# A change to a kernel

A Trainium2 kernel in raw Bass. Each change is traced through the code before it is run; then its result is given, and at the end why.

## The inputs

The reference program's inputs, by name, type and shape:

~~~text
x: float32 [8, 128, 512]
ctx_4096: float32 [8, 128, 512]
g_xattn: float32 [2]
g_ffn: float32 [2]
L0_xattn_Wq: float32 [512, 4096]
L0_xattn_Wk: float32 [512, 1024]
L0_xattn_Wv: float32 [512, 1024]
L0_xattn_Wo: float32 [4096, 512]
L0_xattn_q_norm_w: float32 [128]
L0_xattn_k_norm_w: float32 [128]
L0_ffn_w_gate: float32 [1376, 512]
L0_ffn_w_up: float32 [1376, 512]
L0_ffn_w_down: float32 [512, 1376]
L1_ffn_router_w: float32 [512, 16]
L1_ffn_router_b: float32 [16]
L1_ffn_router_bias: float32 [16]
L1_ffn_ew1: float32 [16, 512, 128]
L1_ffn_eb1: float32 [16, 128]
L1_ffn_ew2: float32 [16, 512, 128]
L1_ffn_eb2: float32 [16, 128]
L1_ffn_ew3: float32 [16, 128, 512]
L1_ffn_eb3: float32 [16, 512]
L1_ffn_sw1: float32 [512, 256]
L1_ffn_sb1: float32 [256]
L1_ffn_sw2: float32 [512, 256]
L1_ffn_sb2: float32 [256]
L1_ffn_sw3: float32 [256, 512]
L1_ffn_sb3: float32 [512]
~~~

## The kernel

This version passes the check below. Parts that the changes do not touch are left out, as marked.

~~~python
from contextlib import ExitStack
import concourse.bass as bass
from concourse import mybir
F32 = mybir.dt.float32
F32R = mybir.dt.float32r
ALU = mybir.AluOpType
ACT = mybir.ActivationFunctionType
AX = mybir.AxisListType
BF16 = mybir.dt.bfloat16
I32 = mybir.dt.int32
I8 = mybir.dt.int8
U32 = mybir.dt.uint32
P = 128
D = 512
KC = D // P
NB = 8
G = 8
R = 4
PAIRS = NB // 2
# ... lines 20 to 27 left out
E = 16
EG = 4
TOP = 2
SHARED = 2
BLOCKS = NB * TOP
TILES = BLOCKS + E - 1
TL = 32
# ... lines 35 to 37 left out
CTX_SCALE = float(P) ** -0.5
# ... lines 39 to 44 stand in the diff
        def sb(name, shape, dt=F32):
            return top.enter_context(nc.sbuf_tensor(name, shape, dt))
        def sem(name):
            return top.enter_context(nc.semaphore(name))
        x_sb = sb("x_sb", [P, NB, D])
        ident = sb("ident", [P, P])
# ... lines 51 to 55 left out
        ln_mv = [sb(f"ln_mv{i}", [P, NB, 2]) for i in range(2)]
# ... lines 57 to 59 left out
        router_wr = sb("router_wr", [P, KC, E])
        router_wh = sb("router_wh", [P, KC, E], F32R)
# ... lines 62 to 67 left out
        pos_row = sb("pos_row", [P, P])
# ... lines 69 to 76 left out
        sel = sb("sel", [P, P])
        sel_t = sb("sel_t", [P, TL + 2], F32R)
# ... lines 79 to 81 left out
        place_id = sb("place_id", [P, TOP * NB])
        start = nc.sbuf_base
        at = [start]
        def put(name, shape, dt=F32):
            size = 4
            for n in shape[1:]:
                size *= n
            t = nc.alloc_sbuf_tensor_at(name, shape, dt, offset=at[0])
            at[0] += -(-size // 32) * 32
            return t
# ... lines 92 to 117 left out
        here = at[0]
        ctx_raw = put("ctx_raw", [P, KC, NB * P])
        at[0] = here
# ... lines 121 to 124 left out
        at[0] = start
# ... lines 126 to 139 left out
        tr_end, at[0] = at[0], tr_at
        twice = put("twice", [P, 2, 2 * D], I32)
        whole = put("whole", [P, 2, 2 * D], I8)
        at[0] = tr_end
        stage_at = at[0]
        at[0] = stage_at - NB * P * 4
        gate_t = put("gate_t", [P, NB * P], F32R)
        at[0] = gu_at
        s_raw = put("s_raw", [P, SHARED, EW])
        at[0] = gu_at - 2 * EW * 4
        weights_at = at[0]
        y_back = put("y_back", [P, NB, TOP * D])
        at[0] = stage_at
# ... lines 153 to 168 stand in the diff
        at[0] += 2 * D * 4 + 2 * D * 4
        bias_t = put("bias_t", [P, EW // 2], F32R)
        inner_at = at[0]
        expert_0_at = inner_at + SHARED * 2 * D * 4
        at[0] = start
        x_cols = put("x_cols", [P, BLOCKS * D])
        at[0] = start + 8 * D * 4
        s_rows = put("s_rows", [P, 4, D])
        moved = [(expert_0_at - weights_at) // 4, (expert_1_at - weights_at) // 4]
        at[0] = weights_at
        weights = put("weights", [P, max(moved) + EW])
        at[0] = inner_at
        iq = put("iq", [P, CH, NB * P], F32R)
        silu_gate = put("silu_gate", [P, 2, D])
        at[0] = inner_at
        at[0] = gu_at + SHARED * EW * 4
        e12_hi = put("e12_hi", [P, 2, 2 * KC, P], F32R)
        e12_lo = put("e12_lo", [P, 2, 2 * KC, P], F32R)
        at[0] = inner_at + 2 * SHARED * 2 * D * 4
# ... lines 188 to 190 left out
        e_h = put("e_h", [P, 2, D])
        h_hi = put("h_hi", [P, SHARED, 2, D], F32R)
        h_lo = put("h_lo", [P, SHARED, 2, D], F32R)
        logits_t = put("logits_t", [E, 2, 4 * P])
        here = at[0]
        at[0] = inner_at
        block_w = put("block_w", [P, 2, 2 * D])
        at[0] = inner_at + 2 * SHARED * 2 * D * 4
        y_rows = put("y_rows", [P, 2, D])
        at[0] = e_h_at + 2 * D * 4
        diagonal = put("diagonal", [P, len(PE_TILES) * TOP, P])
        at[0] = here
        r_score, r_masked, r_work, r_rest, r_both, slot = (
            put(n, [P, NB, E]) for n in ("r_score", "r_masked", "r_work", "r_rest", "r_both", "slot"))
        here = at[0]
# ... lines 206 to 223 stand in the diff
        g_silu = put("g_silu", [P, 2, P])
        g_ht = put("g_ht", [P, 2, P])
        bank = [top.enter_context(nc.psum_tensor(f"bank{i}", [P, 512], F32)) for i in range(8)]
        ln_rows = [first_rows, moe_rows]
# ... lines 228 to 235 left out
        x_loaded = [sem(f"x_loaded{i}") for i in range(PAIRS)]
# ... lines 237 to 240 left out
        ctx_loaded = [sem(f"ctx_loaded{i}") for i in range(PAIRS)]
# ... lines 242 to 247 left out
        ln_transposed = [sem(f"ln_transposed{i}") for i in range(2)]
        ln_hi_ready = [sem(f"ln_hi_ready{i}") for i in range(2)]
        ln_lo_ready = [sem(f"ln_lo_ready{i}") for i in range(2)]
# ... lines 251 to 272 left out
        s_loaded = sem("s_loaded")
# ... lines 274 to 282 stand in the diff
        x_rows_turned, x_cols_ready = sem("x_rows_turned"), sem("x_cols_ready")
        g_done, g_silu_ready, g_ht_ready = sem("g_done"), sem("g_silu_ready"), sem("g_ht_ready")
        block_w_ready = sem("block_w_ready")
# ... lines 286 to 292 stand in the diff
        wd_hi_ready = sem("wd_hi_ready")
# ... lines 294 to 306 left out
        context_done = sem("context_done")
# ... lines 308 to 315 stand in the diff
        e_lo_ready = sem("e_lo_ready")
# ... lines 317 to 319 left out
        h_hi_ready = sem("h_hi_ready")
        h_lo_ready = sem("h_lo_ready")
# ... lines 322 to 334 stand in the diff
            return eng.matmul(out_ap, a_hi, b_hi, start=False, stop=stop)
        def ln_bank(s, i):
            if s == 0 and NB // 2 <= i < NB:
                return bank[i - 2]
            return bank[6 + i % 2] if s == 0 and NB <= i < 2 * NB else bank[2 * s + i % 2]
        shared_order = ((0, 0), (1, 0), (0, 1), (1, 1))
# ... lines 341 to 366 left out
        def _(sp):
# ... lines 368 to 373 left out
            def load_group(g):
                first = isinstance(g, int)
# ... lines 376 to 436 left out
            def load_weights(first, last):
                for e in range(first, last):
                    at_w = moved[e] if e < 2 else e * EW
                    sp.dma_start(weights[:, at_w:at_w + EW], r_w[e, :, :]).then_inc(weights_loaded, 16)
# ... lines 441 to 449 left out
            load_weights(0, 1)
            load_weights(7, 14)
            sp.wait_ge(x2_ready, 2 * NB)
# ... lines 453 to 469 stand in the diff
            sp.wait_ge(stored, 16 * NB)
        @block.gpsimd
        def _(pool):
            pool.memset(ident[:, :], 0.0).then_inc(consts_ready, 1)
# ... lines 474 to 479 left out
            def routing_maps():
# ... lines 481 to 490 left out
                pool.memset(first_step[:, E:E + 1], float(TL)).then_inc(maps_ready, 1)
# ... lines 492 to 494 left out
                pool.memset(sel[:, :], 0.0).then_inc(maps_ready, 1)
# ... lines 496 to 571 left out
            def gu_low(c, j, width):
                pool.wait_ge(gu_hi_ready, c + 1)
                pool.tensor_tensor(gu_lo[:, j, :, :, 0:width].rearrange("p a c n -> p (a c) n"),
                                   gu_raw[:, j, :, :, 0:width].rearrange("p a c n -> p (a c) n"),
                                   gu_hi[:, j, :, :, 0:width].bitcast(F32).rearrange("p a c n -> p (a c) n"),
                                   ALU.subtract).then_inc(gu_lo_ready, 1)
            def wd_low(c, j, width):
                pool.wait_ge(wd_hi_ready, c + 1)
                dst = bass.ds(c, 1)
                pool.tensor_tensor(wd_lo[0:width, dst, :].rearrange("p a n -> p (a n)"), wd_raw[0:width, j, :],
                                   wd_hi[0:width, dst, :].rearrange("p a n -> p (a n)").bitcast(F32),
                                   ALU.subtract).then_inc(wd_lo_ready, 1)
# ... lines 584 to 591 left out
            for t in range(3, NB):
# ... lines 593 to 601 stand in the diff
                                   e12_hi[:, e, :, :].bitcast(F32).rearrange("p c n -> p (c n)"),
                                   ALU.subtract).then_inc(e_lo_ready, 1)
            def outer_low(e):
                pool.wait_ge(e_hi_ready, SHARED + e + 1)
                pool.tensor_tensor(e3_lo[:, e, :], s_raw[:, e, 2 * D:EW], e3_hi[:, e, :].bitcast(F32),
                                   ALU.subtract).then_inc(e_lo_ready, 1)
# ... lines 608 to 615 left out
            def hidden_low(n):
                pool.wait_ge(h_hi_ready, n + 1)
                e, half = shared_order[n]
                pool.tensor_tensor(h_lo[:, e, half, :], e_h[:, n % 2, :], h_hi[:, e, half, :].bitcast(F32),
                                   ALU.subtract).then_inc(h_lo_ready, 1)
# ... lines 621 to 623 left out
            pool.wait_ge(ln_transposed[0], 3 * NB)
            pool.memset(first_rows[:, :, :], 0.0).then_inc(gate_step, 1)
# ... lines 626 to 632 stand in the diff
            pool.wait_ge(gate_step, 4)
# ... lines 634 to 643 stand in the diff
                    .then_inc(x_rows_loaded[j % 4], 16)
            def scatter(j):
                pool.wait_ge(y_rows_ready, j + 1)
                pool.indirect_dma_start(y_dram[:, :], bass.IndirectOffsetOnAxis(ap=place_i[:, j:j + 1], axis=0),
                                        y_rows[:, j % 2, :], None, bounds_check=TOP * NB * P - 1, oob_is_err=False)\
                    .then_inc(y_stored[j % 2], 16)
            for j in range(4):
                gather(j)
            pool.wait_ge(tokens_ready, 2)
# ... lines 653 to 658 left out
        def _(act):
            def ln_high(i, dst, s=0):
                act.wait_ge(ln_transposed[s], i + 1)
                act.activation(dst, ln_bank(s, i)[:, :].rearrange("p (c n) -> p c n", c=KC), ACT.Copy)\
                   .then_inc(ln_hi_ready[s], 1)
            def wkv_high(g):
                act.wait_ge(wkv_loaded, g * 16 + 16)
                act.wait_ge(kv_done, g * (2 * PAIRS))
                act.activation(wkv_hi[:, :, :], wkv_raw[:, :, :], ACT.Copy).then_inc(wkv_hi_ready, 1)
            def wq_high(g):
                act.wait_ge(wq_loaded, g * 16 + 16)
                act.wait_ge(q_done, g * (2 * PAIRS))
                for h in range(R):
                    cols = slice(h * HD, h * HD + HD)
                    act.activation(wq_hi[:, :, cols], wq_raw[:, :, cols], ACT.Copy).then_inc(wq_hi_ready, 1)
            def wo_high(g):
                act.wait_ge(wo_loaded, g * 16 + 16)
                act.wait_ge(y_done, g * NB)
                for h in range(R):
                    act.activation(wo_hi[:, h, :], wo_raw[:, h, :], ACT.Copy).then_inc(wo_hi_ready, 1)
# ... lines 679 to 826 left out
            def outer_high(e):
                act.activation(e3_hi[:, e, :], s_raw[:, e, 2 * D:EW], ACT.Copy).then_inc(e_hi_ready, 1)
            def silu_of(n):
                e, half = shared_order[n]
                act.wait_ge(h_done, 2 * n + 1)
                if n >= 2:
                    act.wait_ge(h_lo_ready, n - 1)
                act.activation(e_h[:, n % 2, :], inner_bank(n, 0)[:, :], ACT.Silu, bias=b12[:, e, 0:1]).then_inc(silu_ready, 1)
            def hidden_high(n):
                e, half = shared_order[n]
                act.wait_ge(h_ready, n + 1)
                act.activation(h_hi[:, e, half, :], e_h[:, n % 2, :], ACT.Copy).then_inc(h_hi_ready, 1)
            def shared_rows(t):
                act.wait_ge(e_done, t + 1)
# ... lines 841 to 847 stand in the diff
# ... lines 848 to 859 left out
            def copy_logits(half):
                act.wait_ge(router_done, half + 1)
                act.activation(logits_t[:, half, :], route_bank[half][0:E, :], ACT.Copy).then_inc(logits_copied, 1)
            for s in range(NB + 3):
# ... lines 864 to 869 left out
# ... lines 870 to 876 stand in the diff
                        act.wait_ge(context_done, s - 1)
                    act.activation(sim[:, :], bank[6][:, 0:P], ACT.Exp, bias=sim_bias[:, :], scale=CTX_SCALE,
                                   accum_out=sim_sum[:, :]).then_inc(sim_exp, 1)
# ... lines 880 to 895 left out
            act.activation(gate_rows_of[:, :, 0:2, 0:E].bitcast(F32R),
                           gate_rows_of[:, :, 2, 0:E].unsqueeze(2).broadcast_to([P, NB, 2, E]), ACT.Copy)\
               .then_inc(gate_step, 1)
            hidden_high(2)
# ... lines 900 to 907 stand in the diff
# ... lines 908 to 910 left out
# ... lines 911 to 917 stand in the diff
# ... lines 918 to 924 left out
            def take_y(j):
                act.wait_ge(r_done, j + 1)
                if j >= 2:
                    act.wait_ge(y_stored[j % 2], 16 * (j // 2))
                act.activation(y_rows[:, j % 2, :], bank[6 + j % 2][:, :], ACT.Copy).then_inc(y_rows_ready, 1)
# ... lines 930 to 932 left out
            for j in range(TILES):
                if j + 1 < TILES:
                    routed_silu(j + 1)
# ... lines 936 to 941 stand in the diff
                act.wait_ge(sum_copied, n + 1)
                act.dma_start(out[t, :, :], x_sb[:, t, :]).then_inc(stored, 16)
        @block.vector
        def _(dve):
            def ln_stats_of(i, t, s=0):
                dve.bn_stats(ln_stats[s][:, i % NB, :], x_sb[:, t, :]).then_inc(ln_stat[s], 1)
                dve.wait_ge(ln_stat[s], 3 * i + 1)
                dve.bn_aggr(ln_mv[s][:, i % NB, :], ln_stats[s][:, i % NB, :]).then_inc(ln_stat[s], 1)
                dve.wait_ge(ln_stat[s], 3 * i + 2)
                dve.tensor_scalar(ln_var[s][:, i % NB, :], ln_mv[s][:, i % NB, 1:2], LN_EPS, None, ALU.add)\
# ... lines 952 to 962 stand in the diff
                dve.tensor_tensor(lo, ln_bank(s, i)[:, :].rearrange("p (c n) -> p c n", c=KC), hi.bitcast(F32),
                                  ALU.subtract).then_inc(ln_lo_ready[s], 1)
# ... lines 965 to 970 left out
            def k_norm(pair):
# ... lines 972 to 974 left out
                for i in range(4):
                    dve.tensor_tensor_reduce(k_junk[:, i, :], k_rows[:, i, :], k_rows[:, i, :], 1.0 / HD, 0.0, ALU.mult,
                                             ALU.add, k_ss[:, i:i + 1]).then_inc(k_ss_ready, 1)
                dve.wait_ge(k_ss_ready, pair * 4 + 4)
                dve.tensor_scalar(k_var[:, :], k_ss[:, :], RMS_EPS, None, ALU.add).then_inc(k_var_ready, 1)
# ... lines 980 to 1202 left out
            def step(ins):
                steps[0] += 1
                ins.then_inc(router_step, 1)
                dve.wait_ge(router_step, steps[0])
# ... lines 1207 to 1282 left out
            def router_choice():
                step(dve.tensor_scalar(r_low[:, :, :], r_above[:, :, :], EG_KEPT - 0.5, LOW, ALU.is_gt, ALU.mult))
                step(dve.tensor_tensor(by_group(r_masked), by_group(r_score), spread(r_low[:, :, :], E // EG), ALU.add))
                first_of_largest(r_masked[:, :, :], E, r_work[:, :, :], r_pick[:, 0, :, :], pick_order[:, 0:NB])
                step(dve.scalar_tensor_tensor(out=r_rest[:, :, :], in0=r_pick[:, 0, :, :], scalar=LOW,
# ... lines 1288 to 1299 stand in the diff
                                              in1=pos_row[:, 0:E], op0=ALU.min, op1=ALU.add))
                step(dve.tensor_scalar(sel_from[:, :], first_step[:, 0:E], token_id[:, 0:1], None, ALU.is_le))
                for col in (0, 32):
                    dve.scalar_tensor_tensor(out=sel[:, col:col + E], in0=first_step[:, 1:E + 1], scalar=token_id[:, 0:1],
                                             in1=sel_from[:, :], op0=ALU.is_gt, op1=ALU.mult).then_inc(sel_step, 1)
            def places():
                step(dve.tensor_tensor(slot[:, :, :], start_slot[:, :].unsqueeze(1).broadcast_to([P, NB, E]),
                                       bank[6][:, 0:NB * E].rearrange("p (t e) -> p t e", e=E), ALU.add))
                step(dve.tensor_tensor(r_mult[:, :, :, :], r_pick[:, :, :, :],
                                       slot[:, :, :].unsqueeze(1).broadcast_to([P, TOP, NB, E]), ALU.mult))
                step(dve.tensor_reduce(dest[:, :].rearrange("p (c t) -> p c t", c=TOP), r_mult[:, :, :, :], AX.X, ALU.add))
                step(dve.tensor_scalar(dest_block[:, :], dest[:, :], 0.5 - P / 2, 1.0 / P, ALU.add, ALU.mult))
# ... lines 1312 to 1348 stand in the diff
                step(dve.tensor_tensor(r_mult[:, :, :, :], r_pick[:, :, :, :],
                                       gates[:, :, :].unsqueeze(1).broadcast_to([P, TOP, NB, E]), ALU.mult))
                step(dve.tensor_reduce(slot_gates[:, :].rearrange("p (c t) -> p c t", c=TOP), r_mult[:, :, :, :], AX.X,
                                       ALU.add))
            def hidden(n):
                e, half = shared_order[n]
                dve.wait_ge(silu_ready, n + 1)
# ... lines 1356 to 1365 stand in the diff
            def routed_hidden(j):
# ... lines 1367 to 1369 left out
                dve.scalar_tensor_tensor(out=g_ht[:, j % 2, :], in0=bank[j % 2][:, P:2 * P], scalar=block_b[:, 1, j:j + 1],
                                         in1=g_silu[:, j % 2, :], op0=ALU.add, op1=ALU.mult).then_inc(g_ht_ready, 1)
            def take_weights(j):
# ... lines 1373 to 1378 left out
                at_w = dve.value_load(offset_i[0:1, j:j + 1], min_val=0, max_val=max(moved))
                dve.tensor_copy(block_w[:, j % 2, :], weights[:, bass.ds(at_w, 2 * D)]).then_inc(block_w_ready, 1)
            def take_biases():
                dve.wait_ge(tokens_done, 2)
                dve.wait_ge(h_lo_ready, 3)
                dve.tensor_copy(block_b[:, :, :].rearrange("p c n -> p (c n)"), bank[6][:, P:P + 2 * TL])\
                    .then_inc(offset_ready, 1)
            def gate_diagonals():
                dve.wait_ge(e_done, NB)
                for t in PE_TILES:
                    for c in range(TOP):
                        col = c * NB + t
                        dve.tensor_scalar(diagonal[:, PE_TILES.index(t) * TOP + c, :], ident[:, :],
# ... lines 1392 to 1399 stand in the diff
            take_logits(0)
# ... lines 1401 to 1403 left out
            router_groups()
# ... lines 1405 to 1419 stand in the diff
                routed_hidden(j)
                if j + 2 < TILES:
# ... lines 1422 to 1431 left out
        def _(pe):
            pe.wait_ge(consts_ready, 6)
# ... lines 1434 to 1440 stand in the diff
                half = i // 2
# ... lines 1442 to 1465 left out
            def kv_half(g, p, half):
                pair = g * PAIRS + p
                first = isinstance(pair, int) and pair == 0 and half == 0
                if half == 0:
                    if p == 0:
                        pe.wait_ge(wkv_lo_ready, 1 if first else 2 * g + 2)
# ... lines 1472 to 1664 left out
            def context(t):
# ... lines 1666 to 1669 left out
                pe.matmul(bank[7][:, :], sim[:, :], ctx_rows[:, t % 2, :], start=True, stop=True)\
# ... lines 1671 to 1677 stand in the diff
                    pe.wait_ge(silu_ready, 1)
# ... lines 1679 to 1689 left out
            def inner_part(n, i, chunks=range(KC)):
                e, half = shared_order[n]
                if i == 0 and 0 in chunks:
                    pe.wait_ge(e_lo_ready, e + 1)
                    if n >= 2:
                        pe.wait_ge(h_ready, n - 1)
                tok = slice(half * D, half * D + D)
                for k in chunks:
                    mm = three(pe, inner_bank(n, i)[:, :], e12_hi[:, e, i * KC + k, :], e12_lo[:, e, i * KC + k, :],
                               xt_hi[:, k, tok], xt_lo[:, k, tok], k == 0, k == KC - 1)
                if KC - 1 in chunks:
                    mm.then_inc(h_done, 1)
            def outer(t):
                half, tok = t // 4, slice(t % 4 * P, t % 4 * P + P)
                if t % 4 == 0:
                    pe.wait_ge(e_lo_ready, 2 * SHARED)
                    pe.wait_ge(h_lo_ready, 2 * half + 2)
# ... lines 1707 to 1713 stand in the diff
                if t < 2:
                    pe.wait_ge(gate_step, 8)
                pe.matmul(bank[4 + t % 2][:, :], gate_t[:, t * P:t * P + P], bias_t[:, 2 * P:EW // 2],
                          start=False, stop=True).then_inc(e_done, 1)
            def turn_gates():
# ... lines 1719 to 1721 left out
                for t in range(NB):
# ... lines 1723 to 1729 stand in the diff
                for back in range(1, NB + 1):
# ... lines 1731 to 1749 stand in the diff
                pe.matmul(bank[6][0:1, 0:TL], expert_at[0:E, :], sel_t[0:E, 0:TL].bitcast(F32), start=True,
                          stop=True)
                pe.matmul(bank[6][0:1, TL:2 * TL], block_at[0:E, 0:1], sel_t[0:E, 0:TL].bitcast(F32), start=True,
# ... lines 1753 to 1758 stand in the diff
                    pe.wait_ge(x_cols_ready, j - 1)
                else:
                    pe.wait_ge(h_ready, 2 * SHARED)
                for c in range(KC):
                    mm = pe.transpose(bank[2 + j % 2][:, c * P:c * P + P], x_rows[:, j % 4, c * P:c * P + P], ident[:, :])
                mm.then_inc(x_rows_turned, 1)
            def routed_inner(j):
                if j < BLOCKS:
# ... lines 1767 to 1791 left out
            for s in range(NB + 2):
# ... lines 1793 to 1810 left out
                if s == NB - 1:
                    pe.wait_ge(down_cut, 4 * (NB - 1) + 2)
                    inner_part(0, 0, range(0, 2))
                if s == NB:
# ... lines 1815 to 1838 stand in the diff
            pe.wait_ge(logits_ready, 2)
# ... lines 1840 to 1853 stand in the diff
            def load_offset(j):
                at_weights.append(pe.value_load(offset_i[0:1, j:j + 1], min_val=0, max_val=max(moved)))
                at_cols.append(pe.value_load(offset_i[0:1, TL + j:TL + j + 1], min_val=0, max_val=min(j, BLOCKS - 1) * D))
# ... lines 1857 to 1862 left out
            for j in range(TILES):
# ... lines 1864 to 1868 left out
                if j + 4 < TILES:
# ... lines 1870 to 1879 stand in the diff
                mm.then_inc(summed, 1)
def kernel(**inputs):
# ... lines 1882 to 1924 left out
    rows_dram = nc.dram_tensor("rows_dram", (NB * P, D), F32, kind="Internal").ap()
    y_dram = nc.dram_tensor("y_dram", (TOP * NB * P, D), F32, kind="Internal").ap()
    build(nc, rows_dram=rows_dram, y_dram=y_dram, out=out, **args)
    r = run_bass_kernel_spmd(nc, [arrays], core_ids=[0])
    return r.results[0]["out"]
~~~

## The check

Each version is built for the chip and then run in the instruction-level simulator with its race detector on. The run must end, and the outputs must be finite and agree with the reference within bounds. A version can fail by a data race, a semaphore race, a deadlock, NaN or inf, wrong values, a read of memory that it has not written, or a refusal by the build. The simulator fills memory that was never written with NaN and refuses most reads of bytes that still belong to an earlier tile.

## Change 1, to the kernel above

~~~diff
--- before.py
+++ after.py
@@ -39,6 +39,7 @@
 LOW = -3.0e38
 EG_KEPT = 2
 PE_TILES = (2, 5)
+LOADS = ((0, 1), (1, 1), (2, 2), (4, 2), (6, 1), (7, 1))
 def build(nc, x, ctx, ctx_t, g_xattn, g_ffn, wq, wkv, wo, q_w, k_w, w_gate, w_up, w_down, router_w, router_b,
           router_bias, s_w, s_b12, r_w, e_b, rows_dram, y_dram, out):
     with ExitStack() as top:
@@ -153,16 +154,12 @@
         ctx_rows = put("ctx_rows", [P, 2, D])
         ctx_cols = put("ctx_cols", [P, 2, KC, P])
         q3 = put("q3", [P, KC, P])
-        sim = put("sim", [P, P])
         rows_at = at[0]
         bias_raw = put("bias_raw", [P, EW // 2])
         at[0] = rows_at
-        moe_rows = put("moe_rows", [P, 2, D])
-        sim_max, sim_bias = put("sim_max", [P, 1]), put("sim_bias", [P, 1])
-        sim_sum, sim_inv = put("sim_sum", [P, 1]), put("sim_inv", [P, 1])
+        moe_rows = put("moe_rows", [P, 3, D])
         at[0] = stage_at
         at_pos = put("at_pos", [P, TOP * NB, P], F32R)
-        at_token = put("at_token", [P, TOP * NB, BLOCKS + TL], F32R)
         at[0] = stage_at
         x_rows = put("x_rows", [P, 4, D])
         expert_1_at = at[0]
@@ -206,18 +203,24 @@
         at[0] = here - 5 * NB * E * 4
         at_block = put("at_block", [P, TOP * NB, BLOCKS])
         at[0] = here
+        sim = put("sim", [P, P])
+        at[0] = here
         r_pick = put("r_pick", [P, TOP, NB, E])
         r_mult = put("r_mult", [P, TOP, NB, E])
         r_gmax, r_above, r_low = (put(n, [P, NB, EG]) for n in ("r_gmax", "r_above", "r_low"))
         r_over, r_same = (put(n, [P, NB, EG, EG]) for n in ("r_over", "r_same"))
         r_stat = put("r_stat", [P, NB])
         pick_order = put("pick_order", [P, TOP * NB])
+        sim_max, sim_bias = put("sim_max", [P, 1]), put("sim_bias", [P, 1])
+        sim_sum, sim_inv = put("sim_sum", [P, 1]), put("sim_inv", [P, 1])
+        at[0] -= 4 * 32
         start_slot, start_block, sel_from = (put(n, [P, E]) for n in ("start_slot", "start_block", "sel_from"))
         first_step = put("first_step", [P, E + 1])
         slots_before = put("slots_before", [P, E, E])
         dest, dest_block, dest_pos, dest_step = (put(n, [P, TOP * NB]) for n in ("dest", "dest_block", "dest_pos",
                                                                                  "dest_step"))
-        at[0] = expert_1_at + 4 * D * 2
+        at[0] = inner_at
+        at_token = put("at_token", [P, TOP * NB, BLOCKS + TL], F32R)
         at_step = put("at_step", [P, TOP * NB, TL])
         at[0] = e_h_at
         block_b = put("block_b", [P, 2, TL])
@@ -274,9 +277,9 @@
         weights_loaded = sem("weights_loaded")
         bias_step = sem("bias_step")
         diagonal_ready, summed, sum_copied = sem("diagonal_ready"), sem("summed"), sem("sum_copied")
-        rows_stored = [sem(f"rows_stored{i}") for i in range(2)]
+        rows_stored = [sem(f"rows_stored{i}") for i in range(3)]
         maps_ready = sem("maps_ready")
-        chosen_ready, ranks_done, sel_step = (sem(n) for n in ("chosen_ready", "ranks_done", "sel_step"))
+        rank_step, sel_step = (sem(n) for n in ("rank_step", "sel_step"))
         offset_ready = sem("offset_ready")
         places_ready, tokens_done, tokens_ready = sem("places_ready"), sem("tokens_done"), sem("tokens_ready")
         x_rows_loaded = [sem(f"x_rows_loaded{i}") for i in range(4)]
@@ -286,7 +289,7 @@
         gate_step = sem("gate_step")
         r_done, y_rows_ready = sem("r_done"), sem("y_rows_ready")
         y_stored = [sem(f"y_stored{i}") for i in range(2)]
-        y_loaded = [sem(f"y_loaded{i}") for i in range(PAIRS)]
+        y_loaded = [sem(f"y_loaded{i}") for i in range(len(LOADS))]
         r_added = sem("r_added")
         gu_hi_ready = sem("gu_hi_ready")
         gu_lo_ready = sem("gu_lo_ready")
@@ -308,8 +311,7 @@
         x3_ready = sem("x3_ready")
         router_done = sem("router_done")
         logits_ready = sem("logits_ready")
-        router_w_hi = sem("router_w_hi")
-        router_w_ready = sem("router_w_ready")
+        router_w_step = sem("router_w_step")
         router_step = sem("router_step")
         router_exp = sem("router_exp")
         e_hi_ready = sem("e_hi_ready")
@@ -322,13 +324,25 @@
         e_done = sem("e_done")
         e_rows_ready = sem("e_rows_ready")
         e_added = sem("e_added")
-        e_direct = sem("e_direct")
         logits_copied = sem("logits_copied")
         logits_turned = sem("logits_turned")
         moe_small_loaded = sem("moe_small_loaded")
         silu_gate_ready = [sem(f"silu_gate_ready{i}") for i in range(2)]
         inter_ready = [sem(f"inter_ready{i}") for i in range(2)]
         dve_tiles = [t for t in range(NB) if t not in PE_TILES]
+        def rows_are_stored(eng):
+            for i in range(3):
+                eng.wait_ge(rows_stored[i], 16 * len(range(i, NB, 3)))
+        def load_y(eng, some):
+            for i in range(2):
+                eng.wait_ge(y_stored[i], 16 * ((TILES + 1 - i) // 2))
+            for n in some:
+                t, count = LOADS[n]
+                eng.dma_start(y_back[:, t:t + count, :],
+                              y_dram[t * TOP * P:(t + count) * TOP * P, :].rearrange("(t p c) n -> p t (c n)", t=count, c=TOP))\
+                   .then_inc(y_loaded[n], 16)
+        def load_of(t):
+            return max(n for n, (first, _) in enumerate(LOADS) if first <= t)
         def three(eng, out_ap, a_hi, a_lo, b_hi, b_lo, start, stop):
             eng.matmul(out_ap, a_lo, b_hi, start=start, stop=False)
             eng.matmul(out_ap, a_hi, b_lo, start=False, stop=False)
@@ -453,17 +467,12 @@
             load_weights(14, E)
             sp.wait_ge(e_lo_ready, 2 * SHARED)
             load_weights(2, 4)
+            sp.wait_ge(ln_transposed[1], NB)
+            rows_are_stored(sp)
+            load_weights(1, 2)
             sp.wait_ge(h_done, 4 * SHARED)
             load_weights(4, 7)
-            sp.wait_ge(tokens_done, 1)
-            load_weights(1, 2)
-            for i in range(2):
-                sp.wait_ge(y_stored[i], 16 * ((TILES + 1 - i) // 2))
-            for t in range(NB):
-                if t >= 4:
-                    sp.wait_ge(y_loaded[t % 4], 16)
-                sp.dma_start(y_back[:, t, :], y_dram[t * TOP * P:(t + 1) * TOP * P, :].rearrange("(p c) n -> p (c n)", c=TOP))\
-                  .then_inc(y_loaded[t % 4], 16)
+            load_y(sp, range(0, len(LOADS), 2))
             for n, t in enumerate(dve_tiles):
                 sp.wait_ge(r_added, TOP * (n + 1))
                 sp.dma_start(out[t, :, :], x_sb[:, t, :]).then_inc(stored, 16)
@@ -593,9 +602,9 @@
                 ln_root(NB + t)
             wd_low(0, 0, P)
             chunks(pool, next_low)
-            pool.wait_ge(router_w_hi, 1)
+            pool.wait_ge(router_w_step, 1)
             pool.tensor_tensor(router_wl[:, :, :], router_wr[:, :, :], router_wh[:, :, :].bitcast(F32),
-                               ALU.subtract).then_inc(router_w_ready, 1)
+                               ALU.subtract).then_inc(router_w_step, 1)
             def inner_low(e):
                 pool.wait_ge(e_hi_ready, e + 1)
                 pool.tensor_tensor(e12_lo[:, e, :, :].rearrange("p c n -> p (c n)"), s_raw[:, e, 0:2 * D],
@@ -626,7 +635,7 @@
             pool.wait_ge(gate_step, 1)
             pool.memset(gate_rows_of[:, :, 0:2, E:SELF], 1.0).then_inc(gate_step, 1)
             hidden_low(1)
-            pool.wait_ge(chosen_ready, 1)
+            pool.wait_ge(rank_step, 1)
             pool.wait_ge(gate_step, 2)
             pool.tensor_tensor(gate_rows_of[:, :, 2, 0:E], chosen_b[:, 0:NB, :], r_score[:, :, :], ALU.mult)\
                 .then_inc(gate_step, 1)
@@ -634,10 +643,8 @@
             pool.tensor_tensor(gate_rows_of[:, :, 2, 0:E], gate_rows_of[:, :, 2, 0:E], gate_rows_of[:, :, 0, 0:E],
                                ALU.subtract).then_inc(gate_step, 1)
             hidden_low(2)
-            hidden_low(3)
             pool.wait_ge(tokens_ready, 1)
-            for i in range(2):
-                pool.wait_ge(rows_stored[i], 8 * NB)
+            rows_are_stored(pool)
             def gather(j):
                 pool.indirect_dma_start(x_rows[:, j % 4, :], None, rows_dram[:, :],
                                         bass.IndirectOffsetOnAxis(ap=token_i[:, j:j + 1], axis=0))\
@@ -841,7 +848,7 @@
                 act.activation(s_rows[:, t, :], bank[4 + t % 2][:, :], ACT.Copy, scale=gate_rows[:, 3:4])\
                    .then_inc(e_rows_ready, 1)
             act.wait_ge(moe_small_loaded, 16 * 7)
-            act.activation(router_wh[:, :, :], router_wr[:, :, :], ACT.Copy).then_inc(router_w_hi, 1)
+            act.activation(router_wh[:, :, :], router_wr[:, :, :], ACT.Copy).then_inc(router_w_step, 1)
             act.activation(bias_t[:, :], bias_raw[:, :], ACT.Copy).then_inc(bias_step, 1)
             def down_whole(t):
                 cols = slice(t % 2 * D, t % 2 * D + D)
@@ -870,7 +877,7 @@
                 if 0 <= s - 3 < NB:
                     t = s - 3
                     ln_high(t, xt_hi[:, :, t * P:t * P + P], 1)
-                    act.dma_start(rows_dram[t * P:t * P + P, :], moe_rows[:, t % 2, :]).then_inc(rows_stored[t % 2], 16)
+                    act.dma_start(rows_dram[t * P:t * P + P, :], moe_rows[:, t % 3, :]).then_inc(rows_stored[t % 3], 16)
                 if 0 <= s - 1 < NB:
                     act.wait_ge(sim_bias_ready, s)
                     if s >= 2:
@@ -900,8 +907,7 @@
             for half in range(2):
                 act.wait_ge(gate_step, 6)
                 act.activation(gate_t[:, half * D:half * D + D], bank[half][:, :], ACT.Copy).then_inc(gate_step, 1)
-            for i in range(2):
-                act.wait_ge(rows_stored[i], 8 * NB)
+            rows_are_stored(act)
             shared_rows(0)
             shared_rows(1)
             silu_of(3)
@@ -911,7 +917,7 @@
             def take_x_cols(j):
                 act.wait_ge(x_rows_turned, j + 1)
                 if j == 8:
-                    act.wait_ge(e_added, 4)
+                    act.wait_ge(e_added, NB)
                 act.activation(x_cols[:, j * D:j * D + D], bank[2 + j % 2][:, :], ACT.Copy)\
                    .then_inc(x_cols_ready, 1)
             def routed_silu(j):
@@ -936,6 +942,7 @@
                 if j + 2 < BLOCKS:
                     take_x_cols(j + 2)
                 take_y(j)
+            load_y(act, range(1, len(LOADS), 2))
             for n, t in enumerate(PE_TILES):
                 act.wait_ge(summed, n + 1)
                 act.activation(x_sb[:, t, :], bank[n][:, :], ACT.Copy).then_inc(sum_copied, 1)
@@ -952,11 +959,12 @@
                    .then_inc(ln_stat[s], 1)
             def ln_rows_of(i, t, s=0):
                 dve.wait_ge(ln_rstd_ready[s], i + 1)
-                if i >= 2:
-                    dve.wait_ge(ln_transposed[s], i - 1)
+                ring = 2 if s == 0 else 3
+                if i >= ring:
+                    dve.wait_ge(ln_transposed[s], i + 1 - ring)
                     if s == 1:
-                        dve.wait_ge(rows_stored[i % 2], 16 * (i // 2))
-                dve.tensor_scalar(ln_rows[s][:, i % 2, :], x_sb[:, t, :], ln_mv[s][:, i % NB, 0:1],
+                        dve.wait_ge(rows_stored[i % 3], 16 * (i // 3))
+                dve.tensor_scalar(ln_rows[s][:, i % ring, :], x_sb[:, t, :], ln_mv[s][:, i % NB, 0:1],
                                   ln_rstd[s][:, i % NB, :], ALU.subtract, ALU.mult).then_inc(ln_row_ready[s], 1)
             def ln_low(i, hi, lo, s=0):
                 dve.wait_ge(ln_hi_ready[s], i + 1)
@@ -1288,12 +1296,13 @@
                                               in1=r_masked[:, :, :], op0=ALU.mult, op1=ALU.add))
                 first_of_largest(r_rest[:, :, :], E, r_work[:, :, :], r_pick[:, 1, :, :], pick_order[:, NB:TOP * NB])
                 dve.tensor_tensor(chosen_b[:, 0:NB, :], r_pick[:, 0, :, :], r_pick[:, 1, :, :], ALU.add)\
-                    .then_inc(chosen_ready, 1)
-            def step_ranges():
-                dve.wait_ge(ranks_done, 1)
+                    .then_inc(rank_step, 1)
+            def start_slots():
+                dve.wait_ge(rank_step, 2)
                 step(dve.tensor_tensor(slots_before[:, :, :], tri[:, :, :],
                                        bank[6][:, NB * E:NB * E + E].unsqueeze(1).broadcast_to([P, E, E]), ALU.mult))
                 step(dve.tensor_reduce(start_slot[:, :], slots_before[:, :, :], AX.X, ALU.add))
+            def step_ranges():
                 step(dve.tensor_scalar(start_block[:, :], start_slot[:, :], 0.5 - P / 2, 1.0 / P, ALU.add, ALU.mult))
                 step(dve.tensor_scalar(start_block[:, :], start_block[:, :], ROUND, ROUND, ALU.add, ALU.subtract))
                 step(dve.scalar_tensor_tensor(out=first_step[:, 0:E], in0=start_block[:, :], scalar=float(BLOCKS - 1),
@@ -1312,37 +1321,39 @@
                 step(dve.tensor_scalar(dest_block[:, :], dest_block[:, :], ROUND, ROUND, ALU.add, ALU.subtract))
                 step(dve.scalar_tensor_tensor(out=dest_pos[:, :], in0=dest_block[:, :], scalar=-float(P), in1=dest[:, :],
                                               op0=ALU.mult, op1=ALU.add))
-                take_selection()
-                step(dve.scalar_tensor_tensor(out=dest_step[:, :], in0=dest_block[:, :], scalar=float(E),
-                                              in1=pick_order[:, :], op0=ALU.add, op1=ALU.subtract))
                 dve.wait_ge(x3_ready, NB)
-                for i in range(2):
-                    dve.wait_ge(rows_stored[i], 8 * NB)
+                rows_are_stored(dve)
                 dve.wait_ge(ln_transposed[1], NB)
                 step(dve.tensor_tensor(at_block[:, :, :], pos_row[:, 0:BLOCKS].unsqueeze(1).broadcast_to([P, TOP * NB, BLOCKS]),
                                        dest_block[:, :].unsqueeze(2).broadcast_to([P, TOP * NB, BLOCKS]), ALU.is_equal))
-                step(dve.tensor_tensor(at_step[:, :, :], pos_row[:, 0:TL].unsqueeze(1).broadcast_to([P, TOP * NB, TL]),
-                                       dest_step[:, :].unsqueeze(2).broadcast_to([P, TOP * NB, TL]), ALU.is_equal))
                 for c in range(TOP):
                     some = slice(c * NB, c * NB + NB)
                     dve.tensor_tensor(at_token[:, some, 0:BLOCKS], at_block[:, some, :],
                                       token_id[:, :].unsqueeze(2).broadcast_to([P, NB, BLOCKS]), ALU.mult)\
                         .then_inc(places_ready, 1)
-                    dve.tensor_tensor(at_token[:, some, BLOCKS:BLOCKS + TL], at_step[:, some, :],
-                                      place_id[:, some].unsqueeze(2).broadcast_to([P, NB, TL]), ALU.mult)\
-                        .then_inc(places_ready, 1)
                     dve.tensor_tensor(at_pos[:, some, :], pos_row[:, :].unsqueeze(1).broadcast_to([P, NB, P]),
                                       dest_pos[:, some].unsqueeze(2).broadcast_to([P, NB, P]), ALU.is_equal)\
                         .then_inc(places_ready, 1)
+            def step_places():
+                step(dve.scalar_tensor_tensor(out=dest_step[:, :], in0=dest_block[:, :], scalar=float(E),
+                                              in1=pick_order[:, :], op0=ALU.add, op1=ALU.subtract))
+                step(dve.tensor_tensor(at_step[:, :, :], pos_row[:, 0:TL].unsqueeze(1).broadcast_to([P, TOP * NB, TL]),
+                                       dest_step[:, :].unsqueeze(2).broadcast_to([P, TOP * NB, TL]), ALU.is_equal))
+                dve.tensor_tensor(at_token[:, :, BLOCKS:BLOCKS + TL], at_step[:, :, :],
+                                  place_id[:, :].unsqueeze(2).broadcast_to([P, TOP * NB, TL]), ALU.mult)\
+                    .then_inc(places_ready, 1)
             def take_selection():
                 dve.wait_ge(sel_step, 3)
                 dve.tensor_copy(sel_t[:, :], bank[7][:, 0:TL + 2]).then_inc(sel_step, 1)
             def take_tokens():
                 dve.wait_ge(tokens_done, 1)
                 dve.tensor_copy(token_i[:, :], bank[7][:, 64:64 + BLOCKS]).then_inc(tokens_ready, 1)
-                dve.wait_ge(tokens_done, 2)
+            def take_places():
+                dve.wait_ge(tokens_done, 3)
                 dve.tensor_scalar(place_i[:, :], bank[7][:, 64 + BLOCKS:64 + BLOCKS + TL], float(NOWHERE), None, ALU.add)\
                     .then_inc(tokens_ready, 1)
+            def take_offsets():
+                dve.wait_ge(tokens_done, 2)
                 dve.tensor_copy(offset_i[:, :], bank[6][0:1, 0:2 * TL]).then_inc(offset_ready, 1)
             def gate_slots():
                 step(dve.tensor_scalar(gates[:, :, :], r_score[:, :, :], gate_rows[:, 3:4], None, ALU.mult))
@@ -1356,10 +1367,15 @@
                 dve.wait_ge(h_done, 2 * n + 2)
                 dve.scalar_tensor_tensor(out=e_h[:, n % 2, :], in0=inner_bank(n, 1)[:, :], scalar=b12[:, e, 1:2],
                                          in1=e_h[:, n % 2, :], op0=ALU.add, op1=ALU.mult).then_inc(h_ready, 1)
+            def hidden_low(n):
+                e, half = shared_order[n]
+                dve.wait_ge(h_hi_ready, n + 1)
+                dve.tensor_tensor(h_lo[:, e, half, :], e_h[:, n % 2, :], h_hi[:, e, half, :].bitcast(F32),
+                                  ALU.subtract).then_inc(h_lo_ready, 1)
             def add_shared(t):
                 dve.wait_ge(e_done, t + 1)
                 dve.scalar_tensor_tensor(out=x_sb[:, t, :], in0=bank[4 + t % 2][:, :], scalar=gate_rows[:, 3:4],
-                                         in1=x_sb[:, t, :], op0=ALU.mult, op1=ALU.add).then_inc(e_direct, 1)
+                                         in1=x_sb[:, t, :], op0=ALU.mult, op1=ALU.add).then_inc(e_added, 1)
             def add_shared_rows(t):
                 dve.wait_ge(e_rows_ready, t + 1)
                 dve.tensor_tensor(x_sb[:, t, :], s_rows[:, t, :], x_sb[:, t, :], ALU.add).then_inc(e_added, 1)
@@ -1392,8 +1408,8 @@
                                           slot_gates[:, col:col + 1], None, ALU.mult).then_inc(diagonal_ready, 1)
             def add_routed(c, t):
                 n = TOP * dve_tiles.index(t) + c
-                dve.wait_ge(y_loaded[t % 4], 16 * (t // 4 + 1))
-                dve.wait_ge(r_added, n) if c else dve.wait_ge(e_added, t + 1) if t < 4 else dve.wait_ge(e_direct, t - 3)
+                dve.wait_ge(y_loaded[load_of(t)], 16)
+                dve.wait_ge(r_added, n) if c else dve.wait_ge(e_added, NB)
                 dve.scalar_tensor_tensor(out=x_sb[:, t, :], in0=y_back[:, t, c * D:c * D + D],
                                          scalar=slot_gates[:, c * NB + t:c * NB + t + 1], in1=x_sb[:, t, :],
                                          op0=ALU.mult, op1=ALU.add).then_inc(r_added, 1)
@@ -1405,15 +1421,21 @@
             hidden(1)
             router_choice()
             hidden(2)
+            start_slots()
+            places()
             step_ranges()
-            places()
+            take_tokens()
             hidden(3)
-            take_tokens()
+            take_selection()
+            take_offsets()
+            hidden_low(3)
+            step_places()
             take_biases()
+            take_places()
+            add_shared(4)
+            add_shared(5)
             take_weights(0)
             take_weights(1)
-            add_shared(4)
-            add_shared(5)
             add_shared(6)
             add_shared(7)
             for j in range(TILES):
@@ -1434,7 +1456,7 @@
             def turn_rows(i, s=0):
                 pe.wait_ge(ln_row_ready[s], i + 1)
                 for c in range(KC):
-                    mm = pe.transpose(ln_bank(s, i)[:, c * P:c * P + P], ln_rows[s][:, i % 2, c * P:c * P + P],
+                    mm = pe.transpose(ln_bank(s, i)[:, c * P:c * P + P], ln_rows[s][:, i % (2 if s == 0 else 3), c * P:c * P + P],
                                       ident[:, :])
                 mm.then_inc(ln_transposed[s], 1)
             def kv_tile(pair, p, i, halves=False):
@@ -1671,7 +1693,7 @@
                   .then_inc(context_done, 1)
             def route(half):
                 pe.wait_ge(ln_lo_ready[1], 4 * half + 4)
-                pe.wait_ge(router_w_ready, 1)
+                pe.wait_ge(router_w_step, 2)
                 if half == 0:
                     pe.wait_ge(down_cut, 4 * (NB - 2) + 2)
                 else:
@@ -1707,7 +1729,7 @@
                 if 2 <= t < 6:
                     pe.wait_ge(e_rows_ready, t - 1)
                 if t >= 6:
-                    pe.wait_ge(e_direct, t - 5)
+                    pe.wait_ge(e_added, t - 5)
                 for e in range(SHARED):
                     three(pe, bank[4 + t % 2][:, :], h_hi[:, e, half, tok], h_lo[:, e, half, tok], e3_hi[:, e, :],
                           e3_lo[:, e, :], e == 0, False)
@@ -1723,7 +1745,7 @@
                     mm = pe.transpose(bank[t // 4][:, t % 4 * P:t % 4 * P + P], rows[:, t, :], ident[:, :])
                 mm.then_inc(gate_step, 1)
             def rank_tokens():
-                pe.wait_ge(chosen_ready, 1)
+                pe.wait_ge(rank_step, 1)
                 width = (NB + 1) * E
                 pe.matmul(bank[6][:, 0:width], before_t[:, :], chosen_b[:, :, :].rearrange("p t e -> p (t e)"),
                           start=True, stop=False)
@@ -1731,19 +1753,20 @@
                     mm = pe.matmul(bank[6][:, back * E:width], ones_b[:, :],
                                    chosen_b[:, 0:NB + 1 - back, :].rearrange("p t e -> p (t e)"), start=False,
                                    stop=(back == NB))
-                mm.then_inc(ranks_done, 1)
+                mm.then_inc(rank_step, 1)
             def turn_selection():
                 pe.wait_ge(sel_step, 2)
                 pe.transpose(bank[7][:, 0:TL + 2], sel[0:TL + 2, :], ident[0:TL + 2, 0:TL + 2])\
                     .then_inc(sel_step, 1)
             def gather_tokens():
+                for c in range(TOP):
+                    pe.wait_ge(places_ready, 2 * c + 2)
+                    for q in range(c * NB, c * NB + NB):
+                        mm = pe.matmul(bank[7][:, 64:64 + BLOCKS], at_pos[:, q, :], at_token[:, q, 0:BLOCKS],
+                                       start=(q == 0), stop=(q == TOP * NB - 1))
+                mm.then_inc(tokens_done, 1)
+            def gather_offsets():
                 pe.wait_ge(sel_step, 4)
-                for c in range(TOP):
-                    pe.wait_ge(places_ready, 3 * c + 3)
-                    for q in range(c * NB, c * NB + NB):
-                        mm = pe.matmul(bank[7][:, 64:64 + BLOCKS + TL], at_pos[:, q, :], at_token[:, q, :], start=(q == 0),
-                                       stop=(q == TOP * NB - 1))
-                mm.then_inc(tokens_done, 1)
                 for i in range(2):
                     pe.matmul(bank[6][:, P + i * TL:P + i * TL + TL], bias_t[:, i * P:i * P + P], sel_t[:, 0:TL],
                               start=True, stop=True)
@@ -1753,6 +1776,12 @@
                           stop=False)
                 pe.matmul(bank[6][0:1, TL:2 * TL], block_at[0:1, 1:2], pos_row[0:1, 0:TL], start=False,
                           stop=True).then_inc(tokens_done, 1)
+            def gather_places():
+                pe.wait_ge(places_ready, 2 * TOP + 1)
+                for q in range(TOP * NB):
+                    mm = pe.matmul(bank[7][:, 64 + BLOCKS:64 + BLOCKS + TL], at_pos[:, q, :],
+                                   at_token[:, q, BLOCKS:BLOCKS + TL], start=(q == 0), stop=(q == TOP * NB - 1))
+                mm.then_inc(tokens_done, 1)
             def turn_x_rows(j):
                 pe.wait_ge(x_rows_loaded[j % 4], 16 * (j // 4 + 1))
                 if j >= 2:
@@ -1815,24 +1844,23 @@
                     inner_part(0, 0, range(3, KC))
                 if s == NB + 1:
                     pe.wait_ge(ln_hi_ready[0], 3 * NB)
-                    inner_part(0, 1, range(0, 2))
+                    inner_part(0, 1)
+                    pe.wait_ge(ln_lo_ready[1], NB - 1)
+                    inner_part(1, 0, range(0, 1))
                 if 0 <= s - 2 < NB:
                     if s - 2 >= 2:
                         pe.wait_ge(ln_lo_ready[1], s - 3)
                     turn_rows(s - 2, 1)
                 if 0 <= s - 1 < NB:
                     context(s - 1)
-            inner_part(0, 1, range(2, KC))
-            pe.wait_ge(ln_lo_ready[1], NB - 1)
-            inner_part(1, 0, range(0, 1))
+            inner_part(1, 0, range(1, 2))
             turn_logits(0)
-            inner_part(1, 0, range(1, 2))
+            inner_part(1, 0, range(2, KC))
             route(1)
-            inner_part(1, 0, range(2, 3))
+            pe.wait_ge(ln_lo_ready[1], NB)
+            inner_part(1, 1, range(0, 1))
             turn_logits(1)
-            inner_part(1, 0, range(3, KC))
-            pe.wait_ge(ln_lo_ready[1], NB)
-            inner_part(1, 1)
+            inner_part(1, 1, range(1, KC))
             inner_part(2, 0)
             inner_part(2, 1)
             inner_part(3, 0)
@@ -1840,14 +1868,17 @@
             pe.wait_ge(bias_step, 3)
             rank_tokens()
             inner_part(3, 1)
-            turn_selection()
             turn_gates()
             outer(0)
             outer(1)
             outer(2)
             gather_tokens()
+            turn_selection()
             outer(3)
-            for t in range(4, NB):
+            gather_offsets()
+            outer(4)
+            gather_places()
+            for t in range(5, NB):
                 outer(t)
             pe.wait_ge(offset_ready, 1)
             at_weights, at_cols = [], []
@@ -1870,10 +1901,10 @@
                     load_offset(j + 4)
             for n, t in enumerate(PE_TILES):
                 pe.wait_ge(diagonal_ready, TOP * (n + 1))
-                pe.wait_ge(e_added, t + 1) if t < 4 else pe.wait_ge(e_direct, t - 3)
+                pe.wait_ge(e_added, NB)
                 pe.wait_ge(r_done, TILES)
                 pe.matmul(bank[n][:, :], ident[:, :], x_sb[:, t, :], start=True, stop=False)
-                pe.wait_ge(y_loaded[t % 4], 16 * (t // 4 + 1))
+                pe.wait_ge(y_loaded[load_of(t)], 16)
                 for c in range(TOP):
                     mm = pe.matmul(bank[n][:, :], diagonal[:, n * TOP + c, :], y_back[:, t, c * D:c * D + D], start=False,
                                    stop=(c == TOP - 1))
~~~

### Trace

1. Hunks in order.
   - `LOADS` is new.
   - `sim` moves from the stage area to `here` (under `r_pick`). `moe_rows` grows to three slots, and the `sim_*` scalars alias `start_slot` and its neighbours.
   - `at_token` and `at_step` move to `inner_at`.
   - `rows_stored` becomes three semaphores.
   - `rank_step` and `router_w_step` each merge two semaphores. `e_direct` merges into `e_added`.
   - `y_loaded` becomes one semaphore per load, with loads on SP and ACT.
   - `load_weights(1, 2)` moves earlier.
   - `hidden_low(3)` leaves Pool for DVE.
   - The dispatch is split. `gather_tokens` (bank 7 columns 64..79), `gather_offsets` and `gather_places` (columns 80..111) give `tokens_done` 1, 2, 3. DVE has `take_tokens`, `take_offsets`, `take_places`.
   - The PE order of the inner parts and outers changes.

2. `moe_rows` ring. For s=1, `i=3` waits `ln_transposed >= 1` and `rows_stored[0] >= 16`, which is row 0's transpose and store. For `i=7`: `ln_transposed >= 5` and `rows_stored[1] >= 32`, after rows 1 and 4. PE reads `i % 3`, and ACT stores from `t % 3`. Totals in `rows_are_stored`: `range(0,8,3)` gives 3, `range(1,8,3)` gives 3, `range(2,8,3)` gives 2, so 48, 48, 32. These match.

3. Early `load_weights(1, 2)`. Expert 1 starts at `stage_at + 8192`. Without `sim`, `moe_rows` starts at `stage_at + 4096 + 4096 + 2048 = stage_at + 10240`, so the load covers `q3` and part of `moe_rows`. The row stores are closed by `rows_are_stored(sp)`, and the transposes by `ln_transposed[1] >= NB`. `turn_rows(7, 1)` is issued at s=9, after `context(7)` at s=8. PE matmuls complete in program order, so the uses on PE that feed that context are over. `at_token` no longer lies there.

4. Merged chain semaphores. `router_w_step`: ACT makes 1, Pool waits 1 and makes 2, PE waits 2. `rank_step`: DVE makes 1, PE waits 1 and makes 2, DVE waits 2. Each increment follows the wait on the one before, so no value is ambiguous.

5. `e_added`. All its increments come from DVE. `add_shared(4)` and `(5)` are issued first, so `outer(6)` waiting 1 and `outer(7)` waiting 2 mean the drains of bank 4 and bank 5. The later waits use the full total of 8. Lines of the DVE loop that would show the four `add_shared_rows` calls are left out; the earlier wait for 4 depended on them equally.

6. Loads of y. `LOADS` covers tiles 0; 1; 2,3; 4,5; 6; 7. `load_of(3)` is 2, `load_of(5)` is 3 and `load_of(7)` is 5. Each semaphore gets 16 once. SP takes indices 0, 2, 4 and ACT takes 1, 3, 5, both after the `y_stored` totals for 31 scatters: 256 and 240. The counts agree.

7. `at_token` at `inner_at`: 16·48·4 = 3072 bytes, then `at_step` 2048, total 5120. `block_w` (8192 bytes) starts at the same address. Could `take_weights(0)` overwrite `at_token` before `gather_places` reads it? DVE runs `take_places`, which waits `tokens_done >= 3`, before `take_weights(0)`. That closes it.

8. `h_lo_ready` now has two writers: Pool for n = 0, 1, 2 and DVE for n = 3. `outer(0)` waits 2 and `outer(4)` waits 4. `outer(0)` precedes `tokens_done` 1, which precedes DVE's `hidden_low(3)`, so its 2 is Pool's. `take_biases` waits `dve.wait_ge(h_lo_ready, 3)` after DVE's own `hidden_low(3)`. Is Pool's n=2 ordered before that?
   - `silu_of(3)` waits only 2. `tokens_done` 1 and 2 come before `outer(4)`. Pool's n=2 follows the `gate_step` subtraction, and its own completion is awaited by no printed line.
   - So 0, 1 and 3 can meet the wait for 3. `block_b` stands at `e_h_at`, apparently `e_h` slot 0, which n=2 reads; the line that sets `e_h_at` is left out. This is a genuine gap in the order.

9. The split of the dispatch and who still reads `at_pos`. The layout is `at[0] = stage_at`, `at_pos = put("at_pos", [P, TOP * NB, P], F32R)`, 16·128·4 = 8192 bytes. Then `at[0] = stage_at` again and `x_rows = put("x_rows", [P, 4, D])`, 4·512·4 = 8192 bytes. The two coincide exactly; `x_rows[:, 0]` lies on `at_pos` q = 0..3, and slot 3 on q = 12..15.
   - Before the change one pass of matmuls over `at_pos` produced tokens and places, and `tokens_done` 1 followed the last of them. `tokens_ready` 1 therefore also freed `at_pos`.
   - After it, `gather_tokens` reads all 16 slots and gives `tokens_done` 1. `take_tokens` copies `token_i` and gives `tokens_ready` 1.
   - Pool: `pool.wait_ge(tokens_ready, 1)`, `rows_are_stored(pool)`, then `for j in range(4): gather(j)`, writing all four `x_rows` slots, so all 8192 bytes.
   - PE meanwhile runs `turn_selection`, `outer(3)`, `gather_offsets`, `outer(4)` and then `gather_places`, whose matmuls read `at_pos[:, q, :]` for q = 0..15.

10. Does any wait hold the gathers behind `gather_places`? The row stores finished before `at_pos` was written, since DVE passed `rows_are_stored(dve)` first. The wait `tokens_ready >= 2`, given by `take_places` after `tokens_done` 3, stands after the four gathers. `gather` itself begins directly with `pool.indirect_dma_start`. PE's only wait in `gather_places` is `places_ready >= 5`; neither it nor those in `outer(4)` concern `x_rows_loaded`. Nothing orders the DMA writes with the PE reads. `gather_places` must also wait for DVE's `step_places`, which is issued after `take_tokens`, so the gathers are released first.

11. Remaining places. `place_i` is written before `tokens_ready` 2, ahead of the scatters. `turn_selection` writes bank 7 columns 0..33 after `gather_tokens` on the same PE queue. DVE's `take_tokens` reads bank 7 after `tokens_done` 1, while `turn_selection` may write that bank without waiting for the copy. The PSUM page says two engines on one bank and quadrant at once collide even at other columns. `sel_step >= 2` comes from `step_ranges`, which precedes `take_tokens`, so this is another unordered pair on bank 7.

12. Weighing. Step 9 is present on every schedule: the gathers overwrite `at_pos` with no order against `gather_places`, and step 11 adds an unordered PSUM bank pair earlier still. The low count of step 8 is a further fault, but less direct. The forecast is a data race; wrong place indices would be its consequence.

Verdict before the run: it fails with a data race (chance of passing: 3 in 100).

### Result

The version failed with a data race.

~~~text
PsumBankConflict: PSUM bank conflict (core 0): DVE READ(bank7) and the earlier PE WRITE(bank7) both use PSUM bank 7, partitions 0-31, and nothing orders them: the earlier instruction is PE instruction #6195 and engine DVE is only synchronized with PE instructions through #6194.
Prior Instruction I-8391 :  PE Matmult wait:S[sel_step]>=2 out=[dt.float32@bank7_set:[[512, 128], [1, 34]]] in=[dt.float32@ident_set:[[128, 34], [1, 34]], dt.float32@sel_set:[[128, 34], [1, 128]]] start_tensor_calc=True stop_tensor_calc=True is_transpose=True tile_size=(64, 128) tile_position=(0, 0)  update:S[sel_step]++1
Current Instruction I-4158 : DVE TensorCopy wait:S[tokens_done]>=1 out=[dt.uint32@token_i_set:[[16, 128], [1, 16]]] in=[dt.float32@bank7_set+64:[[512, 128], [1, 16]]]  update:S[tokens_ready]++1
~~~

## Trying a fix

Step 11's unordered pair: PE #6195 is the `turn_selection` transpose, and DVE, synchronized through #6194 by `tokens_done` 1, reads bank 7 in `take_tokens`. The transpose needs `tokens_ready` 1. Step 9's gathers need `tokens_done` 3, and step 8's `take_biases` needs `h_lo_ready` 4.

~~~diff
--- before.py
+++ after.py
@@ -645,4 +645,5 @@
             hidden_low(2)
             pool.wait_ge(tokens_ready, 1)
+            pool.wait_ge(tokens_done, 3)
             rows_are_stored(pool)
             def gather(j):
@@ -1397,5 +1398,5 @@
             def take_biases():
                 dve.wait_ge(tokens_done, 2)
-                dve.wait_ge(h_lo_ready, 3)
+                dve.wait_ge(h_lo_ready, 4)
                 dve.tensor_copy(block_b[:, :, :].rearrange("p c n -> p (c n)"), bank[6][:, P:P + 2 * TL])\
                     .then_inc(offset_ready, 1)
@@ -1756,4 +1757,5 @@
                 mm.then_inc(rank_step, 1)
             def turn_selection():
+                pe.wait_ge(tokens_ready, 1)
                 pe.wait_ge(sel_step, 2)
                 pe.transpose(bank[7][:, 0:TL + 2], sel[0:TL + 2, :], ident[0:TL + 2, 0:TL + 2])\
~~~

The transpose now follows the `token_i` copy, the gathers follow the last read of `at_pos`, and `take_biases` counts all four low halves. No cycle appears: `take_tokens` needs only `gather_tokens`, and nothing printed before `gather_places` needs a gather. The split dispatch stays, though the gathers start after it. The risk lies in moved buffers and reordered waits that touch left-out lines and that the first fault may have hidden. Chance of passing: 72 in 100.

The patched version passed the check.

The passing run confirms that the three waits together remove the reported conflict and run in the simulator without a deadlock; the patched version was not run on a chip. No run tested the gather wait or the count of 4 alone. The patch cures the fault. It gives up the overlap of the first four gathers with `outer(3)`, `outer(4)` and `gather_places()`; gathering into bytes away from `at_pos`, if any are free then, would keep it.

## Why change 1 failed

The rule is that engines are kept apart by bank and quadrant, not by address, as the Trainium skill's PSUM page states; disjoint columns of one bank do not help. By that page a chip that overlapped the two would raise `PSUM_COLLISION` and could read wrong data, so token indices are at risk (not run).

In the original kernel `turn_selection()` ran first and `gather_tokens()` opened with `pe.wait_ge(sel_step, 4)`, so no write to bank 7 followed `tokens_done` 1 in that exchange.

The trace in hindsight. The forecast was right, and step 11 found the very pair in the message, down to the `sel_step` wait. Step 12 called it "earlier still", which the result bears out, though it put step 9 first and named only that step's consequence, wrong place indices.

Step 8 overreaches with "awaited by no printed line": `outer(4)` waits `h_lo_ready` 4, which includes Pool's increment for n=2. What holds is narrower: in the failing version no printed wait holds `take_biases()` until that instruction is done. That step also rests on the left-out line setting `e_h_at`.

The second faults are not settled by the message, and the passing run does not test them one by one. The patched version has neither: the gathers wait for `tokens_done` 3, and the wait in `take_biases()` becomes 4.

To carry over. When a change reorders PE calls or splits one dispatch, list every PE write to a PSUM bank after the increment that releases another engine's access to that bank. Check that each one in the same quadrant is ordered after that access, by a wait of its own or an earlier one, even at other columns.
